# A change to a kernel

A Trainium2 kernel in raw Bass. Each change is traced through the code before it is run; then its result is given, and at the end why.

## The inputs

From the reference program:

~~~python
kernel_name = 'mk_flamingo_gated_d1_seqx_r4_1cbab5'
~~~

The reference program's inputs, by name, type and shape:

~~~text
x: float32 [2, 1024, 256]
ctx_1024: float32 [2, 64, 256]
g_xattn: float32 [1]
g_ffn: float32 [1]
L0_xattn_Wq: float32 [256, 1024]
L0_xattn_Wk: float32 [256, 1024]
L0_xattn_Wv: float32 [256, 1024]
L0_xattn_Wo: float32 [1024, 256]
L0_xattn_bo: float32 [256]
L0_ffn_gate_w: float32 [256, 8]
L0_ffn_w1: float32 [8, 256, 1024]
L0_ffn_b1: float32 [8, 1024]
L0_ffn_w2: float32 [8, 1024, 256]
L0_ffn_b2: float32 [8, 256]
~~~

## The kernel

This version passes the check below. Parts that the changes do not touch are left out, as marked.

~~~python
import concourse.bass as bass
from concourse import mybir
from contextlib import ExitStack
def gated_cross_attention_moe_kernel(nc, x, xT, ctx_tokens, g_xattn, g_ffn, Wq, Wk, Wv, Wo, bo,
                                     gate_w, w1, b1, w2, b2, out):
    f32 = mybir.dt.float32
    f32r = mybir.dt.float32r
    u32 = mybir.dt.uint32
    i32 = mybir.dt.int32
    ALU = mybir.AluOpType
    ACT = mybir.ActivationFunctionType
    AX = mybir.AxisListType.X
    ds = bass.ds
    P = 128
    B, M, D = ctx_tokens.shape
    S = out.shape[0] // B
    HD = 2 * Wv.shape[-1]
    DH = 64
    H = HD // DH
    E, _, F = w1.shape
    TOP = 2
    NT = B * S // P
    TB = S // P
    KD = D // P
    NP = HD // P
    NF = F // P
    HM = H * M
    CH = 512
    NCH = S // CH
    BANK = 512
    NQ = B * TOP
    SCALE = DH ** -0.5
    EPS = 1e-5
    LEAD, LAG = 2, 3
    assert 2 * DH == P and 2 * M == P and B * M == P and TOP == 2 and NCH == 2 and KD == 2
    def x_block(b, t0, t1):
        first = next(n for n, (part, u0, u1) in enumerate(_X_BLOCKS) if part == b and u0 <= t0 and t1 <= u1)
        assert _X_BLOCKS[first] == (b, t0, t1)
        start = sum(P * (u1 - u0) * D for _, u0, u1 in _X_BLOCKS[:first])
        return x[start:start + P * (t1 - t0) * D].rearrange("(p t d) -> p t d", p=P, d=D)
    out_rows = out.rearrange("(b p t) d -> p b t d", b=B, t=TB)
    cursor = [(nc.sbuf_base + 63) // 64 * 64]
    def place(name, shape, dtype=f32, at=None):
        size = 4
        for n in shape[1:]:
            size *= n
        offset = cursor[0] if at is None else at[0]
        t = nc.alloc_sbuf_tensor_at(name, shape, dtype, offset=offset)
        (cursor if at is None else at)[0] = offset + (size + 31) // 32 * 32
        return t
    xt = place("xt", [P, NT, D])
    ident = place("ident", [P, P])
    gate_sb = place("gate_sb", [P, KD, E])
    stats1 = place("stats1", [P, NT, 6])
    stats2 = stats1
    mean1 = place("mean1", [P, NT])
    rstd1 = place("rstd1", [P, NT])
    mean2 = place("mean2", [P, NT])
    rstd2 = place("rstd2", [P, NT])
    nu_p = place("nu_p", [P, TB])
    ve_x = place("ve_x", [P, NT])
    ve_y = place("ve_y", [P, NT])
    dm = place("dm", [P, TB])
    nu = place("nu", [P, TB])
    gg = place("gg", [1, 2])
    tg_row = place("tg_row", [1, 2])
    tg = place("tg", [P, 2])
    mx = place("mx", [P, 2, H])
    sm = place("sm", [P, 2, H])
    rs = place("rs", [P, 2, H])
    ysum = place("ysum", [P, KD, NT])
    rep = place("rep", [P, KD])
    repb = place("repb", [P, KD, P])
    lg = place("lg", [P, E])
    top = place("top", [P, E])
    gap = place("gap", [P, 2])
    idx = place("idx", [P, B, E], u32)
    idxf = place("idxf", [P, TOP])
    hot = place("hot", [P, TOP, E])
    share = place("share", [P, TOP])
    mix = place("mix", [P, TOP + 1, E])
    b1T = place("b1T", [P, E, NF])
    b2T = place("b2T", [P, E, KD])
    b1m = place("b1m", [P, TOP, NF, E])
    b2m = place("b2m", [P, KD, E])
    ones_row = place("ones_row", [1, P])
    iota = place("iota", [P, E])
    b1sel = place("b1sel", [P, B, TOP, NF])
    b2sel = place("b2sel", [P, B, KD])
    swt = place("swt", [P, NQ])
    bo_rows = place("bo_rows", [M, D])
    warm_w = place("warm_w", [P, P])
    warm = place("warm", [1, 2])
    b2_rows = place("b2_rows", [E, D])
    mixT = place("mixT", [E, P])
    cursor[0] = (cursor[0] + 63) // 64 * 64
    first = [cursor[0]]
    wk_sb = place("wk_sb", [P, KD, HD], at=first)
    wv_sb = place("wv_sb", [P, KD, HD], at=first)
    wo_sb = place("wo_sb", [P, NP, D], at=first)
    wqT = place("wqT", [P, NP, D], at=first)
    kT_sb = place("kT_sb", [P, NP, B, M], at=first)
    vT_sb = place("vT_sb", [P, NP, B, M], at=first)
    ctx_sb = place("ctx_sb", [P, D], at=first)
    ctxT = place("ctxT", [P, KD, P], at=first)
    XT0, XT1 = 6, 14
    raw_home = [cursor[0]]
    xs = [place("xs0", [P, XT1 - XT0, KD, P], at=raw_home)]
    spread = [place("spread0", [P, 2, P, TB - XT0], at=raw_home)]
    assert raw_home[0] <= cursor[0] + 2 * KD * HD * 4
    spread_home = [cursor[0] + 3 * KD * HD * 4]
    spread.append(place("spread1", [P, 2, P, NT - TB], at=spread_home))
    assert spread_home[0] <= cursor[0] + 4 * KD * HD * 4
    first2 = [cursor[0]]
    stage_w1 = [place("stage_w1_0", [P, KD, F], at=first2)]
    stage_w2 = [place("stage_w2_0", [P, NF, D], at=first2)]
    w1_hi = place("w1_hi", [P, KD, F], f32r, at=first2)
    w1_lo = place("w1_lo", [P, KD, F], f32r, at=first2)
    w2_hi = [place("w2_hi_0", [P, NF, D], f32r, at=first2)]
    w2_lo = [place("w2_lo_0", [P, NF, D], f32r, at=first2)]
    w1_home = first2[0] - 4 * KD * F * 4
    first3 = [first2[0]]
    traw_home = [first2[0]]
    oT = place("oT", [P, KD, S], at=first2)
    yb = place("yb", [P, 2, D], at=first3)
    xs.append(place("xs1", [P, NT - XT1, KD, P], at=first3))
    assert first3[0] <= first2[0]
    HF = F // 2
    NB = 7
    wx_home = [w1_home]
    wx_hi = [place("wx_hi_0", [P, NB, HF], f32r, at=wx_home)]
    snap = [place("snap_0", [P, CH], at=wx_home)]
    assert wx_home[0] <= w1_home + 2 * KD * F * 4
    second = [max(first[0], first2[0])]
    second2 = [second[0]]
    a_hi = place("a_hi", [P, KD, B * HM], f32r, at=second)
    a_lo = place("a_lo", [P, KD, B * HM], f32r, at=second)
    vw = place("vw", [P, B * NP, 2 * D], f32r, at=second)
    sx_home = [second[0]]
    sx = place("sx", [P, 2, HM], at=second)
    third = [second[0]]
    pT_hi = place("pT_hi", [P, 2, NP, P], f32r, at=second)
    pT_lo = place("pT_lo", [P, 2, NP, P], f32r, at=second)
    xT_hi = place("xT_hi", [P, 2, KD, P], f32r, at=second)
    xT_lo = place("xT_lo", [P, 2, KD, P], f32r, at=second)
    xn = place("xn", [P, 2, D], at=second)
    yT_home = second[0]
    yT_hi = place("yT_hi", [P, KD, NT * P], f32r, at=second)
    yT_lo = place("yT_lo", [P, KD, NT * P], f32r, at=second)
    t_hi = place("t_hi", [P, 4, CH], f32r, at=second)
    t_lo = place("t_lo", [P, 4, CH], f32r, at=second)
    late_home = [second2[0]]
    stage_w1.append(place("stage_w1_1", [P, KD, F], at=second2))
    stage_w2.append(place("stage_w2_1", [P, NF, D], at=second2))
    wx_lo = [place("wx_lo_0", [P, NB, HF], f32r, at=late_home)]
    snap_late = place("snap_2", [P, CH], at=late_home)
    assert late_home[0] <= second2[0]
    wx_hi.append(place("wx_hi_1", [P, NB, HF], f32r, at=second2))
    snap.append(place("snap_1", [P, CH], at=second2))
    w2_hi.append(place("w2_hi_1", [P, NF, D], f32r, at=second2))
    w2_lo.append(place("w2_lo_1", [P, NF, D], f32r, at=second2))
    h_hi = place("h_hi", [P, 4, CH], f32r, at=second2)
    traw = [place("traw_0", [P, 4, CH], at=second2), place("traw_1", [P, 4, CH], at=traw_home)]
    assert second2[0] <= sx_home[0]
    gel = place("gel", [P, 4, CH], at=sx_home)
    assert sx_home[0] <= third[0]
    h_lo = place("h_lo", [P, 4, CH], f32r, at=third)
    wx_lo.append(place("wx_lo_1", [P, NB, HF], f32r, at=third))
    assert third[0] <= yT_home
    snap.append(snap_late)
    def as_f32(ap):
        return ap.bitcast(f32)
    stack = ExitStack()
    with stack:
        ps = stack.enter_context(nc.psum_tensor("ps", [P, 8, BANK], f32))
        def sem(name):
            return stack.enter_context(nc.semaphore(name))
        ld_ctx, ld_wo = (sem("ld_" + n) for n in ("ctx", "wo"))
        ld_wv = [sem(f"ld_wv_{i}") for i in range(2)]
        ld_wq = [sem(f"ld_wq_{i}") for i in range(2)]
        ld_wk = [sem(f"ld_wk_{i}") for i in range(2)]
        ld_x = [sem(f"ld_x_{i}") for i in range(4)]
        ld_g, ld_bo, ld_gate, ld_b12 = sem("ld_g"), sem("ld_bo"), sem("ld_gate"), sem("ld_b12")
        ld_b2 = sem("ld_b2")
        mixT_done, mixT_ready, b2_done, b2_added = (sem(n) for n in ("mixT_done", "mixT_ready", "b2_done", "b2_added"))
        tile_done, tile_ready, tile_set, last_ready = (
            sem(n) for n in ("tile_done", "tile_ready", "tile_set", "last_ready"))
        ident_ready, zeros_ready, rows_ready = sem("ident_ready"), sem("zeros_ready"), sem("rows_ready")
        warm_ready, guess_ready = sem("warm_ready"), sem("guess_ready")
        bias_done = sem("bias_done")
        tanh_done, tg_spread, tg_ready = sem("tanh_done"), sem("tg_spread"), sem("tg_ready")
        grp_done, grp_act, grp_dve = sem("grp_done"), sem("grp_act"), sem("grp_dve")
        grp_hi = sem("grp_hi")
        stats_done, ln_step, pool_step = sem("stats_done"), sem("ln_step"), sem("pool_step")
        ln_ready, xc_ready = sem("ln_ready"), sem("xc_ready")
        xn_ready, xT_done, xhi_ready, xlo_ready = (
            sem(n) for n in ("xn_ready", "xT_done", "xhi_ready", "xlo_ready"))
        scores_done, head_done, max_done, sub_done, exp_done, sum_done, recip_done, mul_done = (
            sem(n) for n in ("scores_done", "head_done", "max_done", "sub_done", "exp_done", "sum_done",
                             "recip_done", "mul_done"))
        pT_done, phi_ready, plo_ready, out_done, x1_done = (
            sem(n) for n in ("pT_done", "phi_ready", "plo_ready", "out_done", "x1_done"))
        y_ready, yT_done, yhi_ready, ylo_ready = (
            sem(n) for n in ("y_ready", "yT_done", "yhi_ready", "ylo_ready"))
        rep_ready, logits_done, idx_ready, gap_ready, gap_done, sel_ready, mix_ready = (
            sem(n) for n in ("rep_ready", "logits_done", "idx_ready", "gap_ready", "gap_done", "sel_ready", "mix_ready"))
        stat_out, stat_in, xT_raw, xT_ready = (sem(n) for n in ("stat_out", "stat_in", "xT_raw", "xT_ready"))
        y_rstd, x_rstd, xn_by_dve, w1_first = sem("y_rstd"), sem("x_rstd"), sem("xn_by_dve"), sem("w1_first")
        staged_w1 = [sem("staged_w1_0"), sem("staged_w1_1")]
        staged_half = [sem("staged_half_0"), sem("staged_half_1")]
        staged_w2 = [sem("staged_w2_0"), sem("staged_w2_1")]
        w_hi_done, w_lo_done = sem("w_hi_done"), sem("w_lo_done")
        h_done, gelu_done, hhi_ready, hlo_ready, w2_done = (
            sem(n) for n in ("h_done", "gelu_done", "hhi_ready", "hlo_ready", "w2_done"))
        prod_done, snap_done, csum_done = (sem(n) for n in ("prod_done", "snap_done", "csum_done"))
        sum_ready, wx_hi_done, wx_lo_done = (sem(n) for n in ("sum_ready", "wx_hi_done", "wx_lo_done"))
        w2x_hi_done, w2x_lo_done, hhi_by_act = (sem(n) for n in ("w2x_hi_done", "w2x_lo_done", "hhi_by_act"))
        t_raw, t_hi_done, t_lo_done = (sem(n) for n in ("t_raw", "t_hi_done", "t_lo_done"))
        FREE_BANKS, FREE_GELS, FREE_SPLITS = 2, 4, 4
        PIECES0 = 4
        Y_AT = {5: 8, 6: 9, 7: 10, 8: 15}
        Y_BETWEEN = {4: 11, 5: 12, 6: 13, 7: 14}
        MEANS_AT, PICK_AT, SHARES_AT = 8, 11, 12
        LOGITS = [2, 7]
        EARLY = {NT: (0, 1), NT + 1: (2,)}
        EARLY_BANK = [2, 3, 7]
        OWN_BANK = 5
        BEHIND = 4
        BETWEEN = range(4, NF)
        UNITS = NF // 2
        LAST = (NQ - 1) * UNITS - 1
        N0 = NCH * NF
        TURN, FINAL = UNITS, 2 * UNITS
        ALPHA, BETA, DELTA, SPARE = 4, 5, 6, 7
        A11, A12, A22, S1, S2, S3, S4 = range(NB)
        T1, T3, T2, T4 = range(4)
        C11, C22, C12, C21 = range(4)
        WX_ORDER = [A22, A11, A12, S1, S3, S2, S4]
        T_ORDER = [T2, T1, T3, T4]
        T_STEP = {T1: 3, T3: 5, T2: 6, T4: 8}
        RAW, SUMS = 3, 4
        def expert_of(g):
            return 1 + g // UNITS
        def batch_of(g):
            return expert_of(g) // TOP
        def chunk_of(b, col):
            return col if b == 0 else NCH - 1 - col
        def columns(b, col):
            return ds((b * NCH + chunk_of(b, col)) * CH, CH)
        def part_of(i):
            return {C11: (0, 0), C22: (1, 1), C12: (0, 1), C21: (1, 0)}[i]
        def piece_of(g, i):
            row, col = part_of(i)
            return g % UNITS + row * UNITS, chunk_of(batch_of(g), col)
        def h_of(g, i):
            return N0 + 4 * g + i
        def products(g, k):
            return NB * g + k
        def totals(g, i):
            order = (C22, C12) if g < FINAL else (C11, C22, C12)
            return 2 * g + max(0, g - FINAL) + order.index(i) + 1
        def counted(q, n, each):
            return (q - 1) * each + n
        def stage_of(q):
            return 1 if q == 1 else 0
        def raw_block(w, blk):
            k, half = {A11: (0, 0), A12: (1, 0), A22: (1, 1), S1: (1, 1), S3: (0, 1), S2: (0, 0), S4: (1, 0)}[blk]
            return w[:, k, half * HF:(half + 1) * HF]
        T_END = NT - CH // P
        TILE_HOME = [(2, 0), (2, D), (3, 0), (SPARE, 0)]
        def tile_acc(j):
            bank, c0 = TILE_HOME[j]
            return ps[:, bank, c0:c0 + D]
        def back_bank(pair):
            return (DELTA, BETA, DELTA, BETA, BETA, DELTA)[pair]
        def sum_is_through(eng, b, c):
            if b == 0:
                eng.wait_ge(w2_done, FREE_SPLITS + h_of(TURN - 1, (C21, C12)[c]) + 1)
            else:
                eng.wait_ge(w2_done, FREE_SPLITS + h_of(LAST, 0) + 2)
                eng.wait_ge(oTT_done, TB // 2)
        oT0_ready, oT1_ready, oTT_done, x2_done, stored = (
            sem(n) for n in ("oT0_ready", "oT1_ready", "oTT_done", "x2_done", "stored"))
# ... lines 284 to 312 left out
        X_PARTS = [(0, TB // 2), (TB // 2, TB), (TB, NT)]
        X_BY_DVE = X_PARTS[1][0]
        SPREAD_PARTS = [(XT0, TB), (TB, NT)]
# ... lines 316 to 319 left out
        def run_steps(step):
            for s in STEPS:
                step(s, s % 2)
        def active(t):
            return 0 <= t < NT
        def wait_pos(eng, s, v):
            if v > 0:
                eng.wait_ge(s, v)
        block = stack.enter_context(nc.Block())
        @block.sync
        def _(sp):
            def load_x(i, b, t0, t1):
                sp.dma_start(xt[:, b * TB + t0:b * TB + t1, :], x_block(b, t0, t1)).then_inc(ld_x[i], 16)
            sp.dma_start(ctx_sb[:, :], ctx_tokens.rearrange("b m d -> (b m) d")).then_inc(ld_ctx, 16)
            load_x(0, 0, 0, 2)
            sp.dma_start(wk_sb[:, :, HD // 2:HD], Wk[1].rearrange("k p n -> p k n")).then_inc(ld_wk[1], 16)
            load_x(1, 0, 2, TB // 2)
            for half in range(2):
                blocks = slice(half * NP // 2, (half + 1) * NP // 2)
                sp.dma_start(wqT[:, blocks, :], Wq[half]).then_inc(ld_wq[half], 16)
            for half in range(2):
                cols = slice(half * HD // 2, (half + 1) * HD // 2)
                sp.dma_start(wv_sb[:, :, cols], Wv[half].rearrange("k p n -> p k n")).then_inc(ld_wv[half], 16)
            load_x(2, 0, TB // 2, TB)
            sp.dma_start(wo_sb[:, :, :], Wo.rearrange("(k p) n -> p k n", p=P)).then_inc(ld_wo, 16)
            sp.dma_start(bo_rows[:, :], bo.rearrange("(o n) -> o n", o=1).broadcast_to([M, D])).then_inc(ld_bo, 16)
            load_x(3, 1, 0, TB)
            sp.wait_ge(grp_done, number[("kT", 1)] + 1)
            sp.dma_start(xs[0][:, :, :, :], xT[0:P * (XT1 - XT0) * D].rearrange("(p t k i) -> p t k i", p=P, k=KD, i=P)).then_inc(xT_raw, 16)
            sp.dma_start(xs[1][:, :, :, :], xT[P * (XT1 - XT0) * D:P * (NT - XT0) * D].rearrange("(p t k i) -> p t k i", p=P, k=KD, i=P)).then_inc(xT_raw, 16)
            sp.dma_start(gate_sb[:, :, :], gate_w.rearrange("(k p) e -> p k e", p=P)).then_inc(ld_gate, 16)
            sp.dma_start(b1T[:, :, :], b1.rearrange("e (f p) -> p e f", p=P), allow_slow_non_contiguous=True).then_inc(ld_b12, 16)
            sp.dma_start(b2T[:, :, :], b2.rearrange("e (k p) -> p e k", p=P), allow_slow_non_contiguous=True).then_inc(ld_b12, 16)
            sp.dma_start(b2_rows[:, :], b2[:, :]).then_inc(ld_b2, 16)
            sp.wait_ge(grp_done, number[("vT", 1)] + 1)
            for i, (t0, t1) in enumerate(SPREAD_PARTS):
                sp.wait_ge(x_rstd, i + 1)
                for row, stat in enumerate((mean1, rstd1)):
                    sp.dma_start(x_stat[i][row], stat[:, t0:t1]).then_inc(stat_out, 16)
                sp.wait_ge(stat_out, 32 * (i + 1))
                sp.dma_start(spread[i][:, :, :, :].rearrange("p r i t -> p (r i t)"),
                             x_stat[i].rearrange("(o r) i t -> o (r i t)", o=1).broadcast_to([P, 2 * P * (t1 - t0)])).then_inc(stat_in, 16)
            sp.wait_ge(grp_done, len(groups))
            for q in range(NQ):
                b, slot, stage = q // TOP, q % TOP, stage_of(q)
                if q < TOP:
                    sp.wait_ge(*((x1_done, 1) if slot == 0 else (scores_done, NT)))
                elif q == TOP:
                    sp.wait_ge(w_lo_done, PIECES0)
                else:
                    sp.wait_ge(wx_lo_done, counted(q, 0, NB))
                sp.wait_ge(idx_ready, b + 1)
                if q == 0:
                    sp.wait_ge(xlo_ready, NT)
                e = sp.value_load(idx[0:1, b, slot:slot + 1], min_val=0, max_val=E - 1)
                w1_e = w1[ds(e, 1), :, :].rearrange("o (k p) n -> p (o k) n", p=P)
                if q == 0:
                    for half in range(2):
                        cols = slice(half * F // 2, (half + 1) * F // 2)
                        sp.dma_start(stage_w1[stage][:, :, cols], w1_e[:, :, cols]).then_inc(staged_half[half], 16)
                else:
                    sp.dma_start(stage_w1[stage][:, :, :], w1_e).then_inc(staged_w1[stage], 16)
                if q == NQ - 1:
                    sp.wait_ge(w2x_lo_done, counted(q, 0, 2))
                sp.dma_start(stage_w2[stage][:, :, :],
                             w2[ds(e, 1), :, :].rearrange("o (k p) n -> p (o k) n", p=P)).then_inc(staged_w2[stage], 16)
            for i in range(T_END // 2):
                b, t = i * 2 // TB, i * 2 % TB
                sp.wait_ge(x2_done, i + 1)
                sp.dma_start(out_rows[:, b, t:t + 2, :], xt[:, i * 2:i * 2 + 2, :]).then_inc(stored, 16)
            sp.wait_ge(tile_ready, 1)
            sp.dma_start(out_rows[:, B - 1, T_END - TB:T_END - TB + 2, :], xt[:, T_END:T_END + 2, :]).then_inc(stored, 16)
            for t in range(T_END + 2, NT - 1):
                sp.wait_ge(tile_ready, t - T_END)
                sp.dma_start(out_rows[:, B - 1, t - TB:t - TB + 1, :], xt[:, t:t + 1, :]).then_inc(stored, 16)
            sp.wait_ge(stored, 16 * (NT // 2 + 1))
        @block.gpsimd
        def _(pool):
            nc.gpsimd.memset(ident[:, :], 0.0).then_inc(zeros_ready, 1)
            pool.wait_ge(zeros_ready, 1)
            nc.gpsimd.affine_select(out=ident[:, :], in_=ident[:, :], compare_op=ALU.not_equal, fill=1.0,
                                    base=0, pattern=[[-1, P]], channel_multiplier=1).then_inc(ident_ready, 1)
            nc.gpsimd.memset(ones_row[:, :], 1.0).then_inc(rows_ready, 1)
            for e in range(E):
                last = nc.gpsimd.memset(iota[:, e:e + 1], float(e))
            last.then_inc(rows_ready, 1)
            pn = [0]
            def link(ins):
                pn[0] += 1
                ins.then_inc(pool_step, 1)
                pool.wait_ge(pool_step, pn[0])
            def newton(t0, t1, rstd, var, guess):
                r, n = rstd[:, t0:t1], t1 - t0
# ... lines 413 to 423 stand in the diff
            def step(s, par):
                if s in (7, 11, 15):
                    y_rstds((s - 7) // 4)
                t = s + LEAD
                if active(t) and t < XT0 and t != X_BY_DVE:
                    wait_pos(pool, xT_done, t - 1)
                    tile = xt[:, ds(t, 1), :].rearrange("p o d -> p (o d)")
                    nc.gpsimd.tensor_tensor(xn[:, par, :], tile, mean1[:, ds(t, 1)].broadcast_to([P, D]),
                                            ALU.subtract).then_inc(xc_ready, 1)
                    pool.wait_ge(xc_ready, t + (t < X_BY_DVE))
                    nc.gpsimd.tensor_tensor(xn[:, par, :], xn[:, par, :], rstd1[:, ds(t, 1)].broadcast_to([P, D]),
                                            ALU.mult).then_inc(xn_ready, 1)
                t = s - 1
                if active(t):
                    q = (par - 1) % 2
                    pool.wait_ge(recip_done, t + 1)
                    for half in range(2):
                        hs = slice(half * H // 2, (half + 1) * H // 2)
                        pr = sx[:, q, half * BANK:(half + 1) * BANK].rearrange("p (h m) -> p h m", m=M)
                        nc.gpsimd.tensor_tensor(pr, pr, rs[:, q, hs].unsqueeze(2).broadcast_to([P, H // 2, M]),
                                                ALU.mult).then_inc(mul_done, 1)
                if active(s + LEAD) and s + LEAD >= XT0:
                    x_scaled(s + LEAD)
                if s == 1:
                    newton(*X_PARTS[1], rstd1, ve_x, 2)
                    pool.sem_inc(x_rstd, 1)
                if s == 4:
                    newton(*X_PARTS[2], rstd1, ve_x, 3)
                    pool.sem_inc(x_rstd, 1)
            def x_scaled(t):
                i = next(i for i, (t0, t1) in enumerate(SPREAD_PARTS) if t < t1)
                mean, rstd = (spread[i][:, row, :, t - SPREAD_PARTS[i][0]].unsqueeze(1).broadcast_to([P, KD, P])
                              for row in range(2))
                pool.wait_ge(xT_raw, 32)
                pool.wait_ge(stat_in, 16 * (i + 1))
                nc.gpsimd.tensor_tensor(x_raw(t), x_raw(t), mean, ALU.subtract).then_inc(xc_ready, 1)
                pool.wait_ge(xc_ready, t)
                nc.gpsimd.tensor_tensor(x_raw(t), x_raw(t), rstd, ALU.mult).then_inc(xT_ready, 1)
            pool.wait_ge(guess_ready, 1)
            run_steps(step)
        @block.scalar
        def _(act):
            act.dma_start(wk_sb[:, :, 0:HD // 2], Wk[0].rearrange("k p n -> p k n")).then_inc(ld_wk[0], 16)
            act.dma_start(gg[:, 0:1], g_xattn.rearrange("(o n) -> o n", o=1)).then_inc(ld_g, 16)
            act.dma_start(gg[:, 1:2], g_ffn.rearrange("(o n) -> o n", o=1)).then_inc(ld_g, 16)
            def y_high(t, bank, c0, until):
                act.wait_ge(yT_done, until)
                for k in range(KD):
                    last = nc.scalar.activation(yT_hi[:, k, t * P:(t + 1) * P],
                                                ps[:, bank, c0 + k * P:c0 + (k + 1) * P],
                                                ACT.Copy, accum_out=ysum[:, k, t:t + 1])
                last.then_inc(yhi_ready, 1)
            def route(b):
                act.wait_ge(gap_ready, b + 1)
                nc.scalar.activation(gap[:, 1:2], gap[:, 0:1], ACT.Tanh, scale=0.5 / S).then_inc(gap_done, 1)
            def w1_high(half):
                cols = slice(half * F // 2, (half + 1) * F // 2)
                act.wait_ge(staged_half[half], 16)
                nc.scalar.activation(w1_hi[:, :, cols], stage_w1[0][:, :, cols], ACT.Copy).then_inc(w_hi_done, 1)
            def w2_high(half):
                rows = slice(half * NF // 2, (half + 1) * NF // 2)
                act.wait_ge(staged_w2[0], 16)
                act.wait_ge(sel_ready, 1)
                nc.scalar.activation(w2_hi[0][:, rows, :], stage_w2[0][:, rows, :], ACT.Copy,
                                     scale=swt[:, 0:1]).then_inc(w_hi_done, 1)
            act.wait_ge(rows_ready, 1)
            nc.scalar.activation(warm[:, 0:1], ones_row[:, 0:1], ACT.Exp)
            act.wait_ge(ld_g, 32)
            nc.scalar.activation(tg_row[:, :], gg[:, :], ACT.Tanh).then_inc(tanh_done, 1)
            def group(kind, i):
                n = number[(kind, i)]
                bank = ps[:, GRP_BANK[(kind, i)], :]
                if kind in ("kT", "vT"):
                    act.wait_ge(grp_done, n + 1)
                    dst = kT_sb if kind == "kT" else vT_sb
                    nc.scalar.activation(dst[:, 4 * i:4 * i + 4, :, :].rearrange("p m b j -> p (m b j)"), bank, ACT.Copy,
                                         scale=SCALE if kind == "kT" else 1.0).then_inc(grp_act, 1)
                if kind == "A":
                    act.wait_ge(grp_done, n + 1)
                    nc.scalar.activation(a_part(a_hi, i), bank.rearrange("p (m b x) -> p m b x", m=4, b=B),
                                         ACT.Copy).then_inc(grp_hi, 1)
                if kind == "VW":
                    if i % 4 == 0:
                        act.wait_ge(bias_done, i // 4 + 1)
                    else:
                        act.wait_ge(grp_done, n + 1)
                    act.wait_ge(tg_ready, 1)
                    nc.scalar.activation(vw[:, 2 * i:2 * i + 2, 0:D], bank.rearrange("p (m n) -> p m n", m=2),
                                         ACT.Copy, scale=tg[:, 0:1]).then_inc(grp_hi, 1)
            def x_high(t):
                if t < XT0:
                    act.wait_ge(xT_done, t + 1)
                else:
                    act.wait_ge(xT_ready, t - XT0 + 1)
                wait_pos(act, scores_done, t - 1)
                src = ps[:, 7, 0:D].rearrange("p (k i) -> p k i", k=KD) if t < XT0 else x_raw(t)
                nc.scalar.activation(xT_hi[:, t % 2, :, :], src, ACT.Copy).then_inc(xhi_ready, 1)
            group("kT", 0)
            group("kT", 1)
            for g in A0[:7]:
                group(*g)
            x_high(0)
            group(*A0[7])
            group("vT", 0)
            x_high(1)
            def exp_half(t):
                act.wait_ge(sub_done, t + 1)
                nc.scalar.activation(sx[:, t % 2, 0:BANK], sx[:, t % 2, 0:BANK], ACT.Exp).then_inc(exp_done, 1)
            def heads(t):
                par = t % 2
                act.wait_ge(max_done, t + 1)
                wait_pos(act, pT_done, 2 * (t - 1))
                for h in range(H // 2, H):
                    if t < 2 and h == H // 2 + 3:
                        exp_half(t)
                    c0 = h * M
                    last = nc.scalar.activation(sx[:, par, c0:c0 + M], ps[:, 2 * par + 1, c0 - BANK:c0 - BANK + M],
                                                ACT.Exp, bias=mx[:, par, h:h + 1],
                                                accum_out=sm[:, par, h:h + 1])
                last.then_inc(head_done, 1)
            def step(s, par):
                t = s - 2
# ... lines 546 to 741 left out
            act.dma_start(out_rows[:, B - 1, TB - 1:TB, :], xt[:, NT - 1:NT, :]).then_inc(stored, 16)
        @block.vector
        def _(dve):
            ln = [0]
            def link(ins):
                ln[0] += 1
                ins.then_inc(ln_step, 1)
                dve.wait_ge(ln_step, ln[0])
            def norm(t0, t1, mean, rstd, var, parts=range(4)):
# ... lines 751 to 754 left out
                tt, ts, stt = nc.vector.tensor_tensor, nc.vector.tensor_scalar, nc.vector.scalar_tensor_tensor
                if 0 in parts:
                    tt(d, me, mo, ALU.subtract)
                    tt(m, me, mo, ALU.add)
                    link(tt(v, ce, co, ALU.add))
                    ts(m, m, 0.5, None, ALU.mult)
                    tt(d, d, d, ALU.mult)
                    link(ts(v, v, 1.0 / D, EPS, ALU.mult, ALU.add))
                    link(stt(v, d, 0.25, v, ALU.mult, ALU.add))
                    link(ts(r.bitcast(i32), v.bitcast(i32), -0.5, float(0x5F3759DF), ALU.mult, ALU.add))
                for part in (1, 2, 3):
                    if part in parts:
                        link(stt(u, v, -0.5, r, ALU.mult, ALU.mult))
                        link(tt(u, u, r, ALU.mult))
                        link(stt(r, u, 1.5, r, ALU.add, ALU.mult))
# ... lines 770 to 782 left out
            def group(kind, i):
# ... lines 784 to 796 left out
                if kind == "VW":
                    dve.wait_ge(tg_ready, 1)
                    dve.wait_ge(grp_hi, HI_AT[(kind, i)])
                    nc.vector.scalar_tensor_tensor(vw[:, 2 * i:2 * i + 2, D:2 * D],
                                                   bank.rearrange("p (m n) -> p m n", m=2), tg[:, 0:1],
                                                   as_f32(vw[:, 2 * i:2 * i + 2, 0:D]), ALU.mult,
                                                   ALU.subtract).then_inc(grp_dve, 1)
            def out_bias(b):
# ... lines 805 to 807 left out
                nc.vector.tensor_tensor(head0, head0, bo_rows[:, :], ALU.add).then_inc(bias_done, 1)
# ... lines 809 to 818 left out
            x_stats(1, range(2, TB // 2))
# ... lines 820 to 829 left out
            x_stats(2, range(TB // 2, TB))
            def step(s, par):
# ... lines 832 to 850 left out
                if active(t):
                    q = (par - 1) % 2
                    dve.wait_ge(exp_done, t + 1)
                    nc.vector.tensor_reduce(sm[:, q, 0:H // 2], sx[:, q, 0:BANK].rearrange("p (h m) -> p h m", m=M),
                                            AX, ALU.add).then_inc(sum_done, 1)
# ... lines 856 to 859 left out
                if s + LEAD == X_BY_DVE:
# ... lines 861 to 863 left out
                    nc.vector.tensor_scalar(xn[:, par, :], xt[:, x, :], mean1[:, x:x + 1], rstd1[:, x:x + 1],
                                            ALU.subtract, ALU.mult).then_inc(xn_by_dve, 1)
# ... lines 866 to 885 left out
                if active(t):
                    dve.wait_ge(max_done, t + 1)
                    wait_pos(dve, pT_done, 2 * (t - 1))
                    nc.vector.tensor_tensor(sx[:, par, 0:BANK].rearrange("p (h m) -> p h m", m=M),
                                            sc[:, 0:H // 2, :],
                                            mx[:, par, 0:H // 2].unsqueeze(2).broadcast_to([P, H // 2, M]),
                                            ALU.add).then_inc(sub_done, 1)
# ... lines 893 to 903 left out
                if s in (2, 3):
                    x_stats(3, range(TB + 4 * (s - 2), TB + 4 * (s - 2) + 4))
# ... lines 906 to 923 left out
            def residual(t):
# ... lines 925 to 927 left out
                nc.vector.tensor_tensor(tile, ps[:, 6, q * D:(q + 1) * D], tile, ALU.add).then_inc(x1_done, 1)
# ... lines 929 to 938 left out
            def y_tile(t):
                dve.wait_ge(y_rstd, t // 4 + 1)
                wait_pos(dve, yT_done, t - 1)
                nc.vector.tensor_scalar(yb[:, t % 2, :], xt[:, t, :], mean2[:, t:t + 1], rstd2[:, t:t + 1],
                                        ALU.subtract, ALU.mult).then_inc(y_ready, 1)
# ... lines 944 to 948 left out
            def route_means(b):
                link(nc.vector.tensor_reduce(rep[:, :], ysum[:, :, b * TB:(b + 1) * TB], AX, ALU.add))
                nc.vector.tensor_copy(repb[:, :, :], rep[:, :].unsqueeze(2).broadcast_to([P, KD, P])).then_inc(rep_ready, 1)
            def route_pick(b):
                dve.wait_ge(logits_done, b + 1)
                link(nc.vector.tensor_copy(lg[:, :], ps[:, LOGITS[b], D:D + E]))
                link(nc.vector.max(top[:, :], lg[:, :]))
# ... lines 956 to 958 left out
                link(nc.vector.tensor_copy(idxf[:, :], idx[:, b, 0:TOP]))
                nc.vector.tensor_tensor(hot[:, :, :], iota[:, :].unsqueeze(1).broadcast_to([P, TOP, E]),
                                        idxf[:, :].unsqueeze(2).broadcast_to([P, TOP, E]), ALU.is_equal)
            def route_shares(b):
# ... lines 963 to 966 left out
                nc.vector.tensor_scalar(share[:, 0:1], gap[:, 1:2], 0.5, 0.5, ALU.mult, ALU.add)
                link(nc.vector.tensor_scalar(share[:, 1:2], gap[:, 1:2], -0.5, 0.5, ALU.mult, ALU.add))
                nc.vector.tensor_tensor(b1m[:, :, :, :], b1T[:, :, :].rearrange("p e f -> p f e").unsqueeze(1).broadcast_to([P, TOP, NF, E]),
                                        hot[:, :, :].unsqueeze(2).broadcast_to([P, TOP, NF, E]), ALU.mult)
                link(nc.vector.tensor_scalar(sw, share[:, :], tg[:, 1:2], None, ALU.mult))
                link(nc.vector.tensor_reduce(b1sel[:, b, :, :], b1m[:, :, :, :], AX, ALU.add))
                dve.sem_inc(sel_ready, 1)
            def route_mix(b):
                sw = swt[:, b * TOP:(b + 1) * TOP]
                nc.vector.tensor_scalar(mix[:, 0, :], hot[:, 0, :], sw[:, 0:1], None, ALU.mult)
                link(nc.vector.tensor_scalar(mix[:, 1, :], hot[:, 1, :], sw[:, 1:2], None, ALU.mult))
                link(nc.vector.tensor_tensor(mix[:, 2, :], mix[:, 0, :], mix[:, 1, :], ALU.add))
                link(nc.vector.tensor_tensor(b2m[:, :, :], b2T[:, :, :].rearrange("p e k -> p k e"),
                                             mix[:, 2, :].unsqueeze(1).broadcast_to([P, KD, E]), ALU.mult))
                link(nc.vector.tensor_reduce(b2sel[:, b, :], b2m[:, :, :], AX, ALU.add))
# ... lines 982 to 992 left out
            def w2_low(half):
                rows = slice(half * NF // 2, (half + 1) * NF // 2)
                dve.wait_ge(w_hi_done, 2 + half + 1)
                nc.vector.scalar_tensor_tensor(w2_lo[0][:, rows, :], stage_w2[0][:, rows, :], swt[:, 0:1],
                                               as_f32(w2_hi[0][:, rows, :]), ALU.mult,
                                               ALU.subtract).then_inc(w_lo_done, 1)
            run_steps(step)
            def y_tile_1(t):
# ... lines 1001 to 1003 left out
                nc.vector.tensor_scalar(yb[:, t % 2, :], xt[:, t, :], mean2[:, t:t + 1], rstd2[:, t:t + 1],
                                        ALU.subtract, ALU.mult).then_inc(y_ready, 1)
# ... lines 1006 to 1009 left out
            def block_sum(q, i):
# ... lines 1011 to 1017 left out
                nc.vector.tensor_tensor(raw_block(nxt, blk), raw_block(nxt, blk), raw_block(nxt, other),
                                        ALU.add).then_inc(sum_ready, 1)
# ... lines 1020 to 1027 left out
            def rows_low(q, part):
                slot, rows = q % TOP, slice((1 - part) * UNITS, (2 - part) * UNITS)
                dve.wait_ge(w2x_hi_done, counted(q, part + 1, 2))
                nc.vector.scalar_tensor_tensor(w2_lo[slot][:, rows, :], stage_w2[stage_of(q)][:, rows, :],
                                               swt[:, q:q + 1], as_f32(w2_hi[slot][:, rows, :]), ALU.mult,
                                               ALU.subtract).then_inc(w2x_lo_done, 1)
            tt, stt = nc.vector.tensor_tensor, nc.vector.scalar_tensor_tensor
            def whole(b, n, k, col):
                cols = columns(b, col)
                tt(traw[b][:, n, :], as_f32(yT_hi[:, k, cols]), as_f32(yT_lo[:, k, cols]), ALU.add).then_inc(t_raw, 1)
            def differences(b, i):
                t1, t2, t3, t4 = (traw[b][:, n, :] for n in (T1, T2, T3, T4))
                if i == 0:
                    dve.wait_ge(ylo_ready, (b + 1) * TB)
# ... lines 1042 to 1044 left out
                if i == 2:
                    dve.wait_ge(t_raw, 8 * b + 2)
                    tt(t1, t1, t3, ALU.subtract).then_inc(t_raw, 1)
                if i == 3:
                    whole(b, T2, 1, 1)
                if i == 4:
                    dve.wait_ge(t_raw, 8 * b + 4)
                    tt(t3, t2, t3, ALU.subtract).then_inc(t_raw, 1)
                if i == 5:
                    dve.wait_ge(t_raw, 8 * b + 5)
                    stt(t2, t1, -1.0, t2, ALU.mult, ALU.subtract).then_inc(t_raw, 1)
                if i == 6:
                    whole(b, T4, 1, 0)
                if i == 7:
                    dve.wait_ge(t_raw, 8 * b + 7)
                    stt(t4, t2, -1.0, t4, ALU.mult, ALU.subtract).then_inc(t_raw, 1)
            def differences_low(b, i):
                n = T_ORDER[i]
                dve.wait_ge(t_hi_done, 4 * b + i + 1)
                tt(t_lo[:, n, :], traw[b][:, n, :], as_f32(t_hi[:, n, :]), ALU.subtract).then_inc(t_lo_done, 1)
# ... lines 1065 to 1080 left out
            def along_expert_0(n):
                if n < 2:
                    y_tile_1(TB + n)
# ... lines 1084 to 1126 left out
            def second_residual(pair):
                tiles = xt[:, 2 * pair:2 * pair + 2, :]
                dve.wait_ge(oTT_done, pair + 1)
                nc.vector.tensor_tensor(tiles, ps[:, back_bank(pair), :].rearrange("p (t d) -> p t d", t=2), tiles,
                                        ALU.add).then_inc(x2_done, 1)
# ... lines 1132 to 1134 left out
            def b2_row():
# ... lines 1136 to 1138 left out
                nc.vector.tensor_tensor(tiles, row, tiles, ALU.add).then_inc(b2_added, 1)
            def finish(b, c):
# ... lines 1141 to 1143 left out
                nc.vector.tensor_scalar(oT[:, 1, c * CH:(c + 1) * CH], ps[:, 2 * c + 1, :], b2sel[:, b, 1:2],
                                        None, ALU.add).then_inc(oT1_ready, 1)
# ... lines 1146 to 1159 left out
            def block_total(g, k):
# ... lines 1161 to 1163 left out
                nc.vector.tensor_tensor(snap[part][:, :], ps[:, bank, :], snap[part][:, :],
                                        ALU.add).then_inc(csum_done, 1)
# ... lines 1166 to 1249 left out
            for pair in (TB // 2, TB // 2 + 1):
# ... lines 1251 to 1254 left out
            nc.vector.tensor_tensor(pair, ps[:, TILE_HOME[0][0], :].rearrange("p (t d) -> p t d", t=2), pair,
                                    ALU.add).then_inc(tile_ready, 1)
            for t in range(T_END + 2, NT - 1):
                dve.wait_ge(tile_done, t - T_END)
                nc.vector.tensor_tensor(xt[:, t, :], tile_acc(t - T_END), xt[:, t, :], ALU.add).then_inc(tile_ready, 1)
        @block.tensor
        def _(pe):
            mm = nc.tensor.matmul
            pe.wait_ge(warm_ready, 1)
            def warm_up(n):
                for _ in range(n):
# ... lines 1266 to 1332 left out
            def step(s, par):
# ... lines 1334 to 1377 left out
                if active(t):
# ... lines 1379 to 1390 left out
                    boff = (t // TB) * HM
# ... lines 1392 to 1409 left out
                if active(t):
                    if t % TB == 0:
                        wait_group_read(pe, "VW", 4 * (t // TB) + 3)
                    wait_pos(pe, x1_done, t - 1)
                    bm = (t // TB) * NP
# ... lines 1415 to 1430 left out
            def route(b):
                pe.wait_ge(rep_ready, b + 1)
                pe.wait_ge(ylo_ready, (b + 1) * TB)
# ... lines 1434 to 1503 left out
            def back(pair):
                ready = NCH if pair < TB // 2 else NCH + 1
# ... lines 1506 to 1514 left out
            def y_transpose_1(t):
                if t == TB:
                    pe.wait_ge(x1_done, NT)
                if t == TB + 1:
                    pe.wait_ge(gelu_done, FREE_BANKS + 3)
                pe.wait_ge(ylo_ready, max(TB, t - 1))
# ... lines 1521 to 1637 left out
            def last_tiles(g):
# ... lines 1639 to 1643 left out
                for pair in (TB // 2, TB // 2 + 1):
# ... lines 1645 to 1695 left out
~~~

## The check

Each version is built for the chip and then run in the instruction-level simulator with its race detector on. The run must end, and the outputs must be finite and agree with the reference within bounds. A version can fail by a data race, a semaphore race, a deadlock, NaN or inf, wrong values, a read of memory that it has not written, or a refusal by the build. The simulator fills memory that was never written with NaN and refuses most reads of bytes that still belong to an earlier tile.

## Change 1, to the kernel above

~~~diff
--- before.py
+++ after.py
@@ -413,11 +413,11 @@
                 v, u = var[:, t0:t1], nu_p[:, 0:n]
                 tt, ts = nc.gpsimd.tensor_tensor, nc.gpsimd.tensor_scalar
                 pool.wait_ge(guess_ready, guess)
-                for _ in range(3):
-                    link(tt(u, v, r, ALU.mult))
-                    link(tt(u, u, r, ALU.mult))
-                    link(ts(u, u, -0.5, 1.5, ALU.mult, ALU.add))
-                    link(tt(r, u, r, ALU.mult))
+                link(ts(r, v, -0.5, None, ALU.pow))
+                link(tt(u, v, r, ALU.mult))
+                link(tt(u, u, r, ALU.mult))
+                link(ts(u, u, -0.5, 1.5, ALU.mult, ALU.add))
+                link(tt(r, u, r, ALU.mult))
             def y_rstds(i):
                 newton(*Y_PARTS[i], rstd2, ve_y, len(X_PARTS) + i + 1)
                 pool.sem_inc(y_rstd, 1)
~~~

### Trace

1. There is a single hunk, inside `newton` on the gpsimd queue. It removes `for _ in range(3):` with its four linked instructions per trip. It adds `link(ts(r, v, -0.5, None, ALU.pow))` and keeps one copy of the four Newton lines. Buffers touched are `r` (`rstd1` or `rstd2`, columns t0:t1), `v` (`ve_x` or `ve_y`) and `u` (`nu_p`, n columns). The semaphore touched is `pool_step`, through `link`. `guess_ready`, `x_rstd` and `y_rstd` keep their lines.

2. Semaphore counting comes first. `link` does `pn[0] += 1`, `ins.then_inc(pool_step, 1)` and `pool.wait_ge(pool_step, pn[0])`. Before, one call made 12 increments; now it makes 5. The first call, `newton(*X_PARTS[1], ...)` at s == 1, waits for 1, 2, 3, 4, 5. The second call at s == 4 waits for 6 to 10. The `y_rstds` calls at s in (7, 11, 15) give 11 to 15, 16 to 20 and 21 to 25. Every target equals the increments issued so far, because the count is kept in Python. The printed gpsimd block holds no literal threshold on `pool_step`. Could an unseen block wait for a literal such as 12? The printed consumers use `x_rstd` and `y_rstd`, so nothing printed depends on the old count.

3. Who writes `v` before the pow reads it? The vector engine's `norm`, part 0, links the write of `v` at `stt(v, d, 0.25, v, ...)`, then links the guess `ts(r.bitcast(i32), v.bitcast(i32), -0.5, float(0x5F3759DF), ...)`. The lines that increment `guess_ready` and bind `v` to `var` are left out. The old first instruction, `tt(u, v, r, ALU.mult)`, read both `v` and `r` under the same `pool.wait_ge(guess_ready, guess)`. The pow reads only `v`, a subset, after that same wait.

4. Is the new write of `r` a new write-after-write hazard with the vector engine's guess? The old program also wrote `r`, in `tt(r, u, r, ALU.mult)`, and read it earlier. The guess is linked before the following vector work proceeds, and pool starts after `guess_ready`. The guess has to be complete for the old read to be right, so the pow's overwrite comes after it through the same edge.

5. Do readers of `rstd` see an intermediate value? The consumers are sync's `sp.wait_ge(x_rstd, i + 1)` and the vector's `dve.wait_ge(y_rstd, t // 4 + 1)`. `pool.sem_inc(x_rstd, 1)` comes after the final `link`, whose wait is for completion of the last `tt(r, u, r, ...)`. The Trainium skill's GPSIMD page states that consecutive Pool instructions are not a barrier and need a semaphore wait where another core's partitions are read. Here all five instructions are linked, including the pow against the next `tt(u, v, r, ...)`, so the increment still follows the finished value. The vector's wait at `X_BY_DVE` is in lines left out, and its threshold is not altered.

6. Numerics. `v` is the variance plus `EPS` of 1e-5, formed from `ce` + `co` times 1/D and 0.25 d², so `v` is positive; `pow` with exponent -0.5 gives 1/sqrt(v), at most about 316. No zero or negative base appears, so no NaN. Then u = v·r² ≈ 1, u becomes -0.5u + 1.5 ≈ 1, and r stays. If the pow has relative error e, one Newton step leaves about 1.5e²; even e = 1e-3 gives 1.5e-6. The old form started at about 3.4e-2 and took three steps. The accuracy is therefore comparable.

7. Operand legality. `r` and `v` are fp32 SBUF tiles of [128, n], with no PSUM, which the skill forbids to GpSimd. The scalar -0.5 is an immediate; the argument form with `None` as second scalar matches `ts(m, m, 0.5, None, ALU.mult)`, though that one is on the vector engine. Does the Pool engine accept `ALU.pow`? The Trainium skill does not say. No printed line refuses it or shows it in use; this stays the open point.

8. Neighbours: after `newton` at s == 4 comes `pool.sem_inc`, and before it `x_scaled`, which touches `xs` only. The shorter call cannot form a wait cycle, since it adds no cross-engine wait.

9. Weighing: ordering, counts and values close. The riskiest new access is the pow's overwrite of `r`, closed by `pool.wait_ge(guess_ready, guess)` and `link`. The residual risk is a build refusal of `pow` on this engine. The forecast is a pass.

Verdict before the run: it passes the check (chance of passing: 72 in 100).

### Result

The version was refused by the build.

~~~text
AssertionError: tensor_scalar on nc.gpsimd: op0=pow and op1=bypass must each be one of bypass, add, subtract, mult, max, min, is_equal, is_gt, is_ge, is_le, is_lt, the Pool engine's TENSOR_SCALAR op set (neuron-cc: NCC_IXCG966 "Instruction engine check failed (Pool)"; a bit-vector op pair is a Vector-engine-only form there, NCC_IBIR766). not_equal and the bit-vector ops run on nc.vector.tensor_scalar; divide, pow, mod and abs_max on neither engine's tensor_scalar
  line 463, in _: run_steps(step)
  line 322, in run_steps: step(s, s % 2)
  line 448, in step: newton(*X_PARTS[1], rstd1, ve_x, 2)
  line 416, in newton: link(ts(r, v, -0.5, None, ALU.pow))
~~~

## Why change 1 failed

Another version passed the same check. Against the failing version:

~~~diff
--- before.py
+++ after.py
@@ -57,6 +57,7 @@
     rstd1 = place("rstd1", [P, NT])
     mean2 = place("mean2", [P, NT])
     rstd2 = place("rstd2", [P, NT])
+    minus_half = place("minus_half", [P, TB])
     nu_p = place("nu_p", [P, TB])
     ve_x = place("ve_x", [P, NT])
     ve_y = place("ve_y", [P, NT])
@@ -192,7 +193,7 @@
         grp_done, grp_act, grp_dve = sem("grp_done"), sem("grp_act"), sem("grp_dve")
         grp_hi = sem("grp_hi")
         stats_done, ln_step, pool_step = sem("stats_done"), sem("ln_step"), sem("pool_step")
-        ln_ready, xc_ready = sem("ln_ready"), sem("xc_ready")
+        ln_ready, xc_ready, half_ready = sem("ln_ready"), sem("xc_ready"), sem("half_ready")
         xn_ready, xT_done, xhi_ready, xlo_ready = (
             sem(n) for n in ("xn_ready", "xT_done", "xhi_ready", "xlo_ready"))
         scores_done, head_done, max_done, sub_done, exp_done, sum_done, recip_done, mul_done = (
@@ -400,6 +401,7 @@
             nc.gpsimd.affine_select(out=ident[:, :], in_=ident[:, :], compare_op=ALU.not_equal, fill=1.0,
                                     base=0, pattern=[[-1, P]], channel_multiplier=1).then_inc(ident_ready, 1)
             nc.gpsimd.memset(ones_row[:, :], 1.0).then_inc(rows_ready, 1)
+            nc.gpsimd.memset(minus_half[:, :], -0.5).then_inc(half_ready, 1)
             for e in range(E):
                 last = nc.gpsimd.memset(iota[:, e:e + 1], float(e))
             last.then_inc(rows_ready, 1)
@@ -413,7 +415,7 @@
                 v, u = var[:, t0:t1], nu_p[:, 0:n]
                 tt, ts = nc.gpsimd.tensor_tensor, nc.gpsimd.tensor_scalar
                 pool.wait_ge(guess_ready, guess)
-                link(ts(r, v, -0.5, None, ALU.pow))
+                link(tt(r, v, minus_half[:, 0:n], ALU.pow))
                 link(tt(u, v, r, ALU.mult))
                 link(tt(u, u, r, ALU.mult))
                 link(ts(u, u, -0.5, 1.5, ALU.mult, ALU.add))
@@ -460,6 +462,7 @@
                 pool.wait_ge(xc_ready, t)
                 nc.gpsimd.tensor_tensor(x_raw(t), x_raw(t), rstd, ALU.mult).then_inc(xT_ready, 1)
             pool.wait_ge(guess_ready, 1)
+            pool.wait_ge(half_ready, 1)
             run_steps(step)
         @block.scalar
         def _(act):
~~~

The added line `link(ts(r, v, -0.5, None, ALU.pow))`, with `ts` bound to `nc.gpsimd.tensor_scalar`, asks the Pool engine for a tensor_scalar with op0=pow and op1=bypass. The message gives the rule: each op must be one of bypass, add, subtract, mult, max, min, is_equal, is_gt, is_ge, is_le, is_lt. `bypass`, the op1 of a call that names no second op, is in that set; `pow` is not, and the message adds that pow runs on neither engine's tensor_scalar. The assertion is raised while the kernel is being built, at the first call, `newton(*X_PARTS[1], rstd1, ve_x, 2)`, reached from `run_steps(step)`.

The repair replaces the line by `link(tt(r, v, minus_half[:, 0:n], ALU.pow))`, a tensor_tensor whose exponent is a tile. It places `minus_half` as [P, TB], fills it with `nc.gpsimd.memset(minus_half[:, :], -0.5).then_inc(half_ready, 1)`, and waits with `pool.wait_ge(half_ready, 1)` before `run_steps(step)`. This removes the refused instruction and keeps the computation, so it is a cure rather than a silencing of the check. That version passed, which shows that the check accepts pow in a gpsimd tensor_tensor. The tile, semaphore and wait only serve the new operand.

On a chip. The build refuses this version, so no program exists and nothing reaches a chip.

The trace in hindsight. Step 7 went wrong. It asked "Does the Pool engine accept `ALU.pow`?" and left that as "the open point", and step 9 still forecast a pass. The argument form was compared with `ts(m, m, 0.5, None, ALU.mult)`, a vector-engine line with a different op, which says nothing about pow on Pool. The printed code showed the sign: the kernel obtains its reciprocal square roots from a bit-pattern guess, `-0.5, float(0x5F3759DF), ALU.mult, ALU.add`, and Newton steps, and the printed gpsimd tensor_scalar used only mult and add. With the Pool op set known, the added line alone decides the case.

Step 6 says the old form "started at about 3.4e-2"; the printed lines of `norm` run up to three steps on the vector engine, as `parts` selects, and how many ran before the Pool call is not printed, so that figure is unsupported. Step 5's list of consumers omits the Pool engine's own read, `rstd1[:, ds(t, 1)]` in `step`, and step 8 says that `x_scaled` touches `xs` only, although it also reads `spread[i]`; neither slip bears on the refusal. The `pool_step` counts in step 2 recount correctly: 12 before, 5 after. The accuracy estimate in step 6 was not run for the refused version.

To carry over. When a change brings a new ALU op to a gpsimd `tensor_scalar`, check that op against the Pool engine's set for that instruction; pow is refused there, while the passing version has it in `tensor_tensor`.
